# Tail of the expert slot pipeline: later down-projection chunks in the last two slots, and the final hidden half split into quarters

A Trainium2 kernel in raw Bass, reviewed for correctness before it was run.

## The reference

~~~python
import numpy as np
import jax
import jax.numpy as jnp
def _softmax(x, axis=-1):
    return jax.nn.softmax(x, axis=axis)
def _gelu(x):
    return jax.nn.gelu(x, approximate=True)
def _silu(x):
    return jax.nn.silu(x)
def _sigmoid(x):
    return jax.nn.sigmoid(x)
def _layernorm(x, axis=-1, eps=1e-05):
    m = jnp.mean(x, axis=axis, keepdims=True)
    v = jnp.var(x, axis=axis, keepdims=True)
    return (x - m) / jnp.sqrt(v + eps)
def _scatter_add(tgt, idx, src, axis=0):
    return tgt.at[idx].add(src)
def _segment_sum(src, seg, n):
    return jax.ops.segment_sum(src, seg, n)
kernel_name = 'mk_vit_tower_cls_d1_tok_img1024_r4_cda388'
def setup_inputs(seed: int=0):
    np.random.seed(seed)
    _w = jnp.asarray
    def _rec_inputs():
        import jax
        import jax.numpy as jnp
        _rk = jax.random.key(seed)
        x = -0.00016672 + 0.999947 * jax.random.normal(jax.random.fold_in(_rk, 1), (32, 3, 96, 96), jnp.float32)
        cls_tok = 0.02 * jax.random.normal(jax.random.fold_in(_rk, 5), (1, 1, 256), jnp.float32)
        return (x, cls_tok)
    x, cls_tok = _rec_inputs()
    def _L0_tok_setup():
        import jax, jax.numpy as jnp
        import numpy as np
        PATCH = 16
        key = jax.random.key(seed)
        k1, k2, k3 = jax.random.split(key, 3)
        B, C, H, Wd = (64, 3, 96, 96)
        patch_dim = C * PATCH * PATCH
        embed_dim = 256
        x = jax.random.normal(k1, (B, C, H, Wd), dtype=jnp.float32)
        W = jax.random.normal(k2, (embed_dim, patch_dim), dtype=jnp.float32) * patch_dim ** (-0.5)
        b = jax.random.normal(k3, (embed_dim,), dtype=jnp.float32) * 0.01
        return {'x': x, 'W': W, 'b': b}
    _L0_tok_all = _L0_tok_setup()
    _L0_tok_in = {k: v for k, v in _L0_tok_all.items() if k in ('W', 'b')}
    del _L0_tok_all
    def _L0_attn_setup():
        import jax, jax.numpy as jnp
        import numpy as np
        B, S, D, H = (4, 512, 256, 4)
        HD = D // H
        def _reference_tuple_inner(hidden_states, Wq, Wk, Wv, Wo, bo, betas, mem, z):
            b, s, d = hidden_states.shape
            h = betas.shape[1]
            hd = d // h
            def split(x):
                return x.reshape(b, s, h, hd).transpose(0, 2, 1, 3)
            q = split(hidden_states @ Wq.T)
            k = split(hidden_states @ Wk.T)
            v = split(hidden_states @ Wv.T)
            aw = jnp.einsum('bhqd,bhkd->bhqk', q, k)
            causal = jnp.tril(jnp.ones((s, s), bool))
            aw = jnp.where(causal, aw, jnp.finfo(aw.dtype).min)
            p = jax.nn.softmax(aw, axis=-1)
            attn = jnp.einsum('bhqk,bhkd->bhqd', p, v)
            sq = jax.nn.elu(q) + 1.0
            sk = jax.nn.elu(k) + 1.0
            A_mem = jnp.einsum('bhsd,hde->bhse', sq, mem) / (jnp.einsum('bhsd,hdo->bhso', sq, z) + 1e-06)
            g = jax.nn.sigmoid(betas)
            out = g * A_mem + (1.0 - g) * attn
            delta = jnp.einsum('bhsd,hde->bhse', sk, mem) / (jnp.einsum('bhsd,hdo->bhso', sk, z) + 1e-06)
            mem_new = mem + jnp.einsum('bhsd,bhse->hde', sk, v - delta) / b
            z_new = z + jnp.mean(jnp.sum(sk, axis=2), axis=0)[:, :, None]
            out = out.transpose(0, 2, 1, 3).reshape(b, s, d)
            out = out @ Wo.T + bo
            return (out, mem_new, z_new)
        key = jax.random.key(seed)
        ks = jax.random.split(key, 6)
        s = 0.02
        return {'hidden_states': jax.random.normal(ks[0], (B, S, D), jnp.float32), 'Wq': jax.random.normal(ks[1], (D, D), jnp.float32) * s, 'Wk': jax.random.normal(ks[2], (D, D), jnp.float32) * s, 'Wv': jax.random.normal(ks[3], (D, D), jnp.float32) * s, 'Wo': jax.random.normal(ks[4], (D, D), jnp.float32) * s, 'bo': jnp.zeros((D,), jnp.float32), 'betas': jax.random.normal(ks[5], (1, H, 1, 1), jnp.float32), 'mem': jnp.zeros((H, HD, HD), jnp.float32), 'z': jnp.zeros((H, HD, 1), jnp.float32)}
    _L0_attn_all = _L0_attn_setup()
    _L0_attn_in = {k: v for k, v in _L0_attn_all.items() if k in ('Wq', 'Wk', 'Wv', 'Wo', 'bo', 'betas', 'mem', 'z')}
    del _L0_attn_all
    def _L0_ffn_setup():
        import jax, jax.numpy as jnp
        import numpy as np
        D_MODEL = 256
        N_EXPERTS = 8
        TOP_K = 2
        HIDDEN = 4 * D_MODEL
        key = jax.random.key(seed)
        ks = jax.random.split(key, 6)
        B, S = (2, 512)
        x = jax.random.normal(ks[0], (B, S, D_MODEL), dtype=jnp.float32)
        shared_w1 = jax.random.normal(ks[1], (HIDDEN, D_MODEL), dtype=jnp.float32) * 0.02
        shared_w2 = jax.random.normal(ks[2], (D_MODEL, HIDDEN), dtype=jnp.float32) * 0.02
        experts_w1 = jax.random.normal(ks[3], (N_EXPERTS, HIDDEN, D_MODEL), dtype=jnp.float32) * 0.02
        experts_w2 = jax.random.normal(ks[4], (N_EXPERTS, D_MODEL, HIDDEN), dtype=jnp.float32) * 0.02
        gate_w = jax.random.normal(ks[5], (N_EXPERTS, D_MODEL), dtype=jnp.float32) * 0.02
        return {'x': x, 'shared_w1': shared_w1, 'shared_w2': shared_w2, 'experts_w1': experts_w1, 'experts_w2': experts_w2, 'gate_w': gate_w}
    _L0_ffn_all = _L0_ffn_setup()
    _L0_ffn_in = {k: v for k, v in _L0_ffn_all.items() if k in ('shared_w1', 'shared_w2', 'experts_w1', 'experts_w2', 'gate_w')}
    del _L0_ffn_all
    return {'x': x, 'cls_tok': cls_tok, 'L0_tok_W': _L0_tok_in['W'], 'L0_tok_b': _L0_tok_in['b'], 'L0_attn_Wq': _L0_attn_in['Wq'], 'L0_attn_Wk': _L0_attn_in['Wk'], 'L0_attn_Wv': _L0_attn_in['Wv'], 'L0_attn_Wo': _L0_attn_in['Wo'], 'L0_attn_bo': _L0_attn_in['bo'], 'L0_attn_betas': _L0_attn_in['betas'], 'L0_attn_mem': _L0_attn_in['mem'], 'L0_attn_z': _L0_attn_in['z'], 'L0_ffn_shared_w1': _L0_ffn_in['shared_w1'], 'L0_ffn_shared_w2': _L0_ffn_in['shared_w2'], 'L0_ffn_experts_w1': _L0_ffn_in['experts_w1'], 'L0_ffn_experts_w2': _L0_ffn_in['experts_w2'], 'L0_ffn_gate_w': _L0_ffn_in['gate_w']}
def reference(x, cls_tok, L0_tok_W, L0_tok_b, L0_attn_Wq, L0_attn_Wk, L0_attn_Wv, L0_attn_Wo, L0_attn_bo, L0_attn_betas, L0_attn_mem, L0_attn_z, L0_ffn_shared_w1, L0_ffn_shared_w2, L0_ffn_experts_w1, L0_ffn_experts_w2, L0_ffn_gate_w):
    import jax
    import jax.numpy as jnp
    def _L0_tok_ref(x, W, b):
        import jax, jax.numpy as jnp
        import numpy as np
        PATCH = 16
        B, C, H, Wd = x.shape
        ph = pw = PATCH
        gh, gw = (H // ph, Wd // pw)
        patches = x.reshape(B, C, gh, ph, gw, pw)
        patches = patches.transpose(0, 2, 4, 1, 3, 5).reshape(B, gh * gw, C * ph * pw)
        out = jnp.einsum('bnp,dp->bnd', patches, W) + b
        return out
    def _L0_attn_ref(hidden_states, Wq, Wk, Wv, Wo, bo, betas, mem, z):
        import jax, jax.numpy as jnp
        import numpy as np
        B, S, D, H = (4, 512, 256, 4)
        HD = D // H
        def _reference_tuple_inner(hidden_states, Wq, Wk, Wv, Wo, bo, betas, mem, z):
            b, s, d = hidden_states.shape
            h = betas.shape[1]
            hd = d // h
            def split(x):
                return x.reshape(b, s, h, hd).transpose(0, 2, 1, 3)
            q = split(hidden_states @ Wq.T)
            k = split(hidden_states @ Wk.T)
            v = split(hidden_states @ Wv.T)
            aw = jnp.einsum('bhqd,bhkd->bhqk', q, k)
            causal = jnp.tril(jnp.ones((s, s), bool))
            aw = jnp.where(causal, aw, jnp.finfo(aw.dtype).min)
            p = jax.nn.softmax(aw, axis=-1)
            attn = jnp.einsum('bhqk,bhkd->bhqd', p, v)
            sq = jax.nn.elu(q) + 1.0
            sk = jax.nn.elu(k) + 1.0
            A_mem = jnp.einsum('bhsd,hde->bhse', sq, mem) / (jnp.einsum('bhsd,hdo->bhso', sq, z) + 1e-06)
            g = jax.nn.sigmoid(betas)
            out = g * A_mem + (1.0 - g) * attn
            delta = jnp.einsum('bhsd,hde->bhse', sk, mem) / (jnp.einsum('bhsd,hdo->bhso', sk, z) + 1e-06)
            mem_new = mem + jnp.einsum('bhsd,bhse->hde', sk, v - delta) / b
            z_new = z + jnp.mean(jnp.sum(sk, axis=2), axis=0)[:, :, None]
            out = out.transpose(0, 2, 1, 3).reshape(b, s, d)
            out = out @ Wo.T + bo
            return (out, mem_new, z_new)
        return _reference_tuple_inner(hidden_states, Wq, Wk, Wv, Wo, bo, betas, mem, z)[0]
    def _L0_ffn_ref(x, shared_w1, shared_w2, experts_w1, experts_w2, gate_w):
        import jax, jax.numpy as jnp
        import numpy as np
        D_MODEL = 256
        N_EXPERTS = 8
        TOP_K = 2
        HIDDEN = 4 * D_MODEL
        B, S, D = x.shape
        T = B * S
        x_flat = x.reshape(T, D)
        shared = jnp.einsum('td,dh->th', x_flat, shared_w1.T)
        shared = jnp.einsum('th,hd->td', jax.nn.silu(shared), shared_w2.T)
        gate_logits = x_flat @ gate_w.T
        top_k_gates, top_k_idx = jax.lax.top_k(gate_logits, TOP_K)
        top_k_gates = jax.nn.softmax(top_k_gates, axis=1)
        gates = jnp.zeros((T, N_EXPERTS), dtype=x.dtype)
        gates = gates.at[jnp.arange(T)[:, None], top_k_idx].set(top_k_gates)
        h = jnp.einsum('td,ehd->teh', x_flat, experts_w1)
        expert_out = jnp.einsum('teh,edh->ted', jax.nn.silu(h), experts_w2)
        selected = jnp.einsum('ted,te->td', expert_out, gates)
        return (shared + selected).reshape(B, S, D)
    h = _L0_tok_ref(x, L0_tok_W, L0_tok_b)
    h = jnp.concatenate([jnp.broadcast_to(cls_tok, (h.shape[0], 1, h.shape[2])), h], axis=1)
    h = h + _L0_attn_ref(_layernorm(h, axis=-1), L0_attn_Wq, L0_attn_Wk, L0_attn_Wv, L0_attn_Wo, L0_attn_bo, L0_attn_betas, L0_attn_mem, L0_attn_z)
    h = h + _L0_ffn_ref(_layernorm(h, axis=-1), L0_ffn_shared_w1, L0_ffn_shared_w2, L0_ffn_experts_w1, L0_ffn_experts_w2, L0_ffn_gate_w)
    return h
_drawn_inputs = setup_inputs
def setup_inputs(seed=0):
    import zlib
    import numpy as np
    out = dict(_drawn_inputs(seed))
    spreads = {'L0_attn_bo': (0.0, 2.0), 'L0_attn_mem': (0.0, 0.1), 'L0_attn_z': (0.0, 0.1)}
    factors = {'cls_tok': 60.097,
     'L0_attn_Wk': 64.0,
     'L0_attn_Wv': 64.0,
     'L0_ffn_shared_w1': 8.0,
     'L0_ffn_shared_w2': 8.0,
     'L0_ffn_experts_w1': 23.279,
     'L0_ffn_experts_w2': 8.0,
     'L0_ffn_gate_w': 22.898}
    for name, (base, spread) in spreads.items():
        noise = np.random.default_rng([zlib.crc32(name.encode()), seed]).standard_normal(out[name].shape)
        drawn = base * np.exp(spread * noise) if base else spread * noise
        out[name] = jnp.asarray(drawn.astype(out[name].dtype))
    for name, factor in factors.items():
        out[name] = (out[name] * factor).astype(out[name].dtype)
    return out
~~~

## The kernel before

This version passed the check below.

Parts that the change does not touch are left out, as marked.

~~~python
from contextlib import ExitStack
import concourse.bass as bass
from concourse import mybir
ALU = mybir.AluOpType
ACT = mybir.ActivationFunctionType
F32 = mybir.dt.float32
F16 = mybir.dt.float16
U32 = mybir.dt.uint32
I32 = mybir.dt.int32
AX_X = mybir.AxisListType.X
P = 128
IMAGES, SEQ, D = 32, 37, 256
PER_TILE = 3
T = PER_TILE * SEQ
NT = -(-IMAGES // PER_TILE)
TOKENS = IMAGES * SEQ
LAST = TOKENS - (NT - 1) * T
HEADS, HD = 4, 64
KC = D // P
PATCH = 768
PC = PATCH // P
EXPERTS, HIDDEN = 8, 1024
HC = HIDDEN // P
SLOT_TILES = (2 * TOKENS + EXPERTS * (P - 1)) // P
EPS = 1e-5
ROUND = 1.5 * 2.0 ** 23
X_SCALE, W_SCALE, H_SCALE, G_SCALE = 64.0, 64.0, 16.0, 2.0 ** 14
CHUNK = 1024
CHUNKS = 4
UP_CHUNKS = 2
ACT_HI = 8
EW = CHUNKS * 2 * CHUNK
STAGES = 6
EARLY = 4
EMBED_PARTS = 3
WARM = 37
RING = 7
PATCH_RING = 3
ROWS = 4
POOL_ROWS = 5
DVE_XLN = (0, 1, 2, NT - 2)
PRODUCTS = ((0, 0, 0), (0, 0, 1), (0, 1, 0), (0, 1, 1), (1, 0, 0), (1, 0, 1))
UNITS = 10
UNIT = -(-TOKENS // UNITS)
def build(nc, patches, w_embed, embed_bias, w_qk, w_v, w_o, out_bias, betas, mem_z, w_ffn, w_gate,
          ident, ident16, causal, before, valid, token_id, dummy_id, lower, iota, steps, out):
    x_rows = nc.dram_tensor("x_rows", [NT * T, 2 * D], F16, kind="Internal").ap()
    with ExitStack() as ctx:
        def sb(name, shape, dt=F32):
            return ctx.enter_context(nc.sbuf_tensor(name, shape, dt))
        def sem(name):
            return ctx.enter_context(nc.semaphore(name))
        bank = [ctx.enter_context(nc.psum_tensor(f"bank{i}", [P, 512], F32)) for i in range(8)]
# ... lines 54 to 102 left out
        PATCH_CHUNK = EARLY * CHUNKS + used[0] // CHUNK
# ... lines 104 to 216 left out
        beta_exp = sem("beta_exp")
        mem_scaled = sem("mem_scaled")
        gate_hi = sem("gate_hi")
        gate_pair_ready = sem("gate_pair_ready")
        ones_ready = sem("ones_ready")
        dve_step = sem("dve_step")
        members_ready = sem("members_ready")
        ranks_ready = sem("ranks_ready")
        tile_values_ready = sem("tile_values_ready")
        tables_ready = sem("tables_ready")
        inverse_ready = sem("inverse_ready")
        slots_known = sem("slots_known")
        experts_known = sem("experts_known")
        proj_hi = sem("proj_hi")
        proj_lo = sem("proj_lo")
        w_hi = sem("w_hi")
        w_lo = sem("w_lo")
        slot_rows_in = [sem(f"slot_rows_in{i}") for i in range(4)]
        x_turned = sem("x_turned")
        x_t_ready = sem("x_t_ready")
        hid_ready = sem("hid_ready")
        hid_acted = sem("hid_acted")
        hi_ready = sem("hi_ready")
        lo_ready = sem("lo_ready")
        y_ready = sem("y_ready")
        y_half = sem("y_half")
        y_scaled = sem("y_scaled")
        shared_out = [sem(f"shared_out{i}") for i in range(3)]
        added = sem("added")
        def staged(eng, c):
            eng.wait_ge(stage_in[c % STAGES], 16 * (c // STAGES + 1))
        NCHUNK = (EXPERTS + 1) * CHUNKS
        STEPS = NT + 5
        STEP_CHUNKS = [0, 0, 0, 1, 1, 1, 1, 1, 1, 1, 1, 1]
        STEP_CHUNKS += [0] * (STEPS - len(STEP_CHUNKS))
        FRONT_CHUNKS = sum(STEP_CHUNKS)
        DRAIN_CHUNKS = 4
        assert FRONT_CHUNKS + DRAIN_CHUNKS <= EARLY * CHUNKS
        def chunks_at(step):
            if not 0 <= step < STEPS:
                return range(0)
            first = sum(STEP_CHUNKS[:step])
            return range(first, first + STEP_CHUNKS[step])
        LATE_SHARED = [0, 0, 0, 0, 1, 1, 1, 2, 2, 2]
        LATE_SLOT = [2, 2, 2, 2, 2, 2, 2]
        LATE_COUNTS = LATE_SHARED + LATE_SLOT
        assert FRONT_CHUNKS + DRAIN_CHUNKS + sum(LATE_COUNTS) == NCHUNK
        def late_at(n):
            if n >= len(LATE_COUNTS):
# ... lines 266 to 281 left out
        def embed_bank(t):
            if t == 1:
                return bank[1][0:T, D:2 * D]
            return bank[3 if t == 2 else 4][0:T, 0:D]
        def y_place(j):
            return 2 if j == SLOT_TILES - 1 else j % 2
        block = ctx.enter_context(nc.Block())
        def rows_bank(t):
            return bank[3] if t < NT - 3 else bank[0]
        def logits_in(t):
            at = bank[1] if t <= NT - 7 else bank[6]
            return at[0:T, D:D + 2 * EXPERTS]
        def up_bank(n, half_):
            return 1 + 4 * half_ if n < UNITS else 2 * (n % 2) + half_
        def down_bank(n):
# ... lines 297 to 304 left out
        def _(sp):
# ... lines 306 to 318 left out
            for part_ in range(EMBED_PARTS):
                each = PC // EMBED_PARTS
                sp.dma_start(s_we[:, part_ * each:(part_ + 1) * each].rearrange("p a b -> p (a b)"),
                             w_embed[:, part_ * each * D:(part_ + 1) * each * D]
                             ).then_inc(embed_in[part_], 16)
            sp.dma_start(s_eb[0:T], embed_bias).then_inc(bias_in, 16)
            load_patches(1)
# ... lines 326 to 331 left out
            for dst, src in ((s_causal[0:T], causal), (s_id, ident), (s_beta, betas),
                             (s_mem_z.rearrange("p a b -> p (a b)"), mem_z),
                             (s_wo.rearrange("p a b -> p (a b)"), w_o),
                             (s_wg.rearrange("p a b -> p (a b)"), w_gate)):
                sp.dma_start(dst, src).then_inc(attn_in, 16)
            load_patches(4)
            for dst, src in ((s_before[0:T], before), (s_valid[0:T], valid), (s_tid[0:T], token_id),
                             (s_dummy[:], dummy_id), (s_lower[0:T], lower), (s_iota[:], iota),
                             (s_steps[0:T], steps)):
                sp.dma_start(dst, src).then_inc(route_in, 16)
            sp.wait_ge(dummy_zero, 1)
            sp.dma_start(out[TOKENS:TOKENS + P], y[:, 2]).then_inc(dummy_out, 16)
# ... lines 344 to 361 left out
        def _(pe):
# ... lines 363 to 482 left out
            def logits(t):
# ... lines 484 to 499 left out
                mm.then_inc(logits_ready, 1)
            def turn(src):
                for q in range(4):
                    mm = nc.tensor.transpose(bank[4][:].bitcast(F16)[:, q * P:(q + 1) * P],
# ... lines 504 to 528 left out
            def shared_down(n, half_):
                pe.wait_ge(lo_ready, 2 * n + half_ + 1)
                if half_ == 0:
                    if n == 0:
# ... lines 533 to 589 left out
            turn_xln(s)
            mix_values(s - 3)
            def ranks():
                pe.wait_ge(members_ready, 1)
                pe.wait_ge(attn_ready, NT)
                pe.wait_ge(route_in, 7 * 16)
                pe.wait_ge(ones_ready, 1)
                flat = bank[7][0:T, 0:(NT + 1) * 8]
                nc.tensor.matmul(flat, s_before[0:T, :], member[0:T].rearrange("p a b -> p (a b)"),
                                 start=True, stop=False)
                for t in range(NT):
                    later = flat[:, (t + 1) * 8:].rearrange("p (a b) -> p a b", b=8)
                    src = member[0:T, t:t + 1, :].broadcast_to([T, NT - t, 8])
                    mm = nc.tensor.matmul(later, ones[0:T, :], src, start=False, stop=(t == NT - 1))
                mm.then_inc(ranks_ready, 1)
            def inverse():
                pe.wait_ge(tables_ready, 1)
                pe.wait_ge(tile_values_ready, 1)
                for a in range(2 * NT):
                    mm = nc.tensor.matmul(bank[7][:, 0:5 * SLOT_TILES], in_row[0:T, a],
                                          in_tile[0:T, a].rearrange("p c b -> p (c b)"),
                                          start=(a == 0), stop=(a == 2 * NT - 1))
                mm.then_inc(inverse_ready, 1)
            def narrow_chunk(n, b, base, c):
                if c % 4 == 0:
                    pe.wait_ge(lo_ready, 2 * n + c // 4 + 1)
                at = base + 2 * KC * CHUNK + c * 2 * D
                for hid, w in ((hid_hi, 0), (hid_hi, 1), (hid_lo, 0)):
                    mm = nc.tensor.matmul(bank[5 + b][:, 0:D], hid[:, b, c * P:(c + 1) * P],
                                          weights[:, bass.ds(at + w * D, D)],
                                          start=(c == 0 and hid is hid_hi and w == 0),
                                          stop=(c == HC - 1 and hid is hid_lo))
                if c == HC - 1:
                    mm.then_inc(y_ready, 1)
            turn_prob(NT - 4)
            turn_rows(NT - 7)
            project_qk(NT - 2)
            logits(NT - 7)
            turn_attn(NT - 5)
            scores(NT - 3)
            project_v(NT - 2)
            project_out(NT - 5)
            turn_xln(NT - 1)
            mix_values(NT - 4)
            turn_rows(NT - 6)
            turn_prob(NT - 3)
            logits(NT - 6)
            project_qk(NT - 1)
            turn_attn(NT - 4)
# ... lines 639 to 684 left out
            base_of = {}
            def know(j):
                base_of[j] = nc.values_load_multi_w_load_instructions(
                    expert_of[0:1, j:j + 1], engines=[mybir.EngineType.PE], min_val=EW, max_val=EXPERTS * EW,
                    skip_runtime_bounds_check_because="an expert's number is clamped to 1..EXPERTS where "
                                                      "expert_of is written")[1][0]
            def rows_of(j):
                pe.wait_ge(slot_rows_in[j % 4], 16 * (j // 4 + 1))
                if j == 0:
                    pe.wait_ge(h2_ready, NT)
                turn(slot_rows[:, j % 4])
            shared_down(UNITS - 2, 0)
            rows_of(0)
            shared_down(UNITS - 2, 1)
            pe.wait_ge(experts_known, 1)
            know(0)
            know(1)
            def up_chunk(n, b, m, base, c):
                o = bank[2 * b + c // 4][:, c % 4 * P:c % 4 * P + m]
                col = c * P
                for k in range(KC):
                    for w, x in ((0, 0), (0, 1), (1, 0)):
                        mm = nc.tensor.matmul(
                            o, weights[:, bass.ds(base + 2 * k * CHUNK + 2 * (col - col % D)
                                                  + w * D + col % D, P)],
                            x_t[:, b, (2 * x + k) * P:(2 * x + k) * P + m],
                            start=(k == 0 and w + x == 0), stop=(k == 1 and w == 1))
                if c % 4 == 3:
                    mm.then_inc(hid_ready, 1)
            def down_chunk(n, b, m, base, c):
                if c % 4 == 0:
                    pe.wait_ge(lo_ready, 2 * n + c // 4 + 1)
                at = base + 2 * KC * CHUNK + c * 2 * D
                nc.tensor.matmul(bank[5 + b][0:m, :], hid_hi[:, b, c * P:c * P + m],
                                 weights[:, bass.ds(at, 2 * D)], start=(c == 0), stop=False)
                mm = nc.tensor.matmul(bank[5 + b][0:m, 0:D], hid_lo[:, b, c * P:c * P + m],
                                      weights[:, bass.ds(at, D)], start=False, stop=(c == HC - 1))
                if c == HC - 1:
                    mm.then_inc(y_ready, 1)
            def first_slot():
                wait_split(pe, CHUNKS + UP_CHUNKS)
                n = UNITS
                pe.wait_ge(x_t_ready, 1)
                for c in range(HC):
                    up_chunk(n, 0, P, base_of[0], c)
                    if c == 5:
                        rows_of(1)
                    if c % 4 == 0:
                        pe.wait_ge(lo_ready, 2 * (UNITS - 1) + c // 4 + 1)
                    if c == 0:
                        pe.wait_ge(y_scaled, UNITS - 2)
                    shared_chunk(UNITS - 1, c)
                pe.wait_ge(y_scaled, UNITS - 1)
            def slot_step(j):
                this_expert, last_expert = base_of[j], base_of[j - 1]
                if j < EXPERTS:
                    wait_split(pe, (j + 1) * CHUNKS + UP_CHUNKS)
                n, b = UNITS + j, j % 2
                pe.wait_ge(x_t_ready, j + 1)
                for c in range(HC):
                    up_chunk(n, b, P, this_expert, c)
                    if c == 4 and j + 1 < SLOT_TILES:
                        rows_of(j + 1)
                        know(j + 1)
                    if c == 0 and j <= EXPERTS:
                        wait_split(pe, (j + 1) * CHUNKS)
                    down_chunk(n - 1, 1 - b, P, last_expert, c)
            def last_slot(j):
                this_expert, last_expert = base_of[j], base_of[j - 1]
                n, b = UNITS + j, j % 2
                pe.wait_ge(x_t_ready, j + 1)
                for c in range(HC):
                    up_chunk(n, b, P, this_expert, c)
                    if c < HC // 2:
                        narrow_chunk(n - 1, 1 - b, last_expert, 2 * c)
                        narrow_chunk(n - 1, 1 - b, last_expert, 2 * c + 1)
            first_slot()
            for j in range(1, SLOT_TILES - 1):
                slot_step(j)
            last_slot(SLOT_TILES - 1)
            for c in range(HC):
                narrow_chunk(UNITS + SLOT_TILES - 1, (SLOT_TILES - 1) % 2, base_of[SLOT_TILES - 1], c)
        @block.scalar
        def _(act):
            def exps(t):
                act.wait_ge(max_ready, t + 1)
                if t >= 2:
                    act.wait_ge(prob_turned, t - 1)
                for hd in range(HEADS):
                    src = bank[7 * (hd % 2)][0:T, (hd // 2) * T:(hd // 2 + 1) * T]
                    top_ = 2 * (hd % 2) + hd // 2
                    last = nc.scalar.activation(prob[0:T, t % 2, hd * T:(hd + 1) * T], src, ACT.Exp,
                                                bias=neg_max[0:T, t % 2, top_:top_ + 1])
                last.then_inc(prob_ready, 1)
            def copy_xln_t(t):
                act.wait_ge(xln_turned, t + 1)
                if t >= 2:
                    act.wait_ge(v_ready, t - 1)
                nc.scalar.copy(xln_t[:, t % 2], bank[1][:].bitcast(F16)[:, 0:512].rearrange(
                    "p (a b) -> p a b", b=128)[:, :, 0:T]).then_inc(xln_t_ready, 1)
            def copy_prob_t(t):
                act.wait_ge(prob_turned, t + 1)
                if t >= 2:
                    act.wait_ge(mixed_ready, t - 1)
# ... lines 789 to 801 left out
            def copy_qk(t):
# ... lines 803 to 805 left out
                nc.scalar.mul(qk_t[:, t % 2].rearrange("p a b -> p (a b)"),
                              bank[5][:, 0:4 * T], 1.0 / (X_SCALE * W_SCALE)).then_inc(qk_copied, 1)
            def copy_v(t):
                act.wait_ge(v_ready, t + 1)
                if t >= 3:
                    act.wait_ge(mixed_ready, t - 2)
                nc.scalar.mul(v[0:T, t % 3, :, 0:HD],
                              bank[6][0:T, 0:D].rearrange("p (a b) -> p a b", b=HD),
                              1.0 / (X_SCALE * W_SCALE)).then_inc(v_copied, 1)
            def tanh_q(t):
                act.wait_ge(qk_copied, t + 1)
                if t >= 2:
                    act.wait_ge(sq_ready, t - 1)
                nc.scalar.activation(q_den[:, t % 2].rearrange("p a b -> p (a b)"),
                                     qk_t[:, t % 2, 0:2].rearrange("p a b -> p (a b)"),
                                     ACT.Tanh, scale=0.5).then_inc(q_tanh_ready, 1)
                act.wait_ge(q_tanh_ready, t + 1)
                nc.scalar.activation(q_den[:, t % 2].rearrange("p a b -> p (a b)"),
                                     q_den[:, t % 2].rearrange("p a b -> p (a b)"),
                                     ACT.Copy, scale=-0.5, bias=0.5).then_inc(q_den_ready, 1)
            def split_hi(c):
                staged(act, c)
                nc.scalar.mul(hi_of(c), staged_of(c), W_SCALE).then_inc(w_hi, 1)
            def norm1(t):
                act.wait_ge(rstd1, t + 1)
# ... lines 831 to 854 left out
            def tanh_gaps():
                act.wait_ge(gap_ready, 1)
                nc.scalar.activation(gate_gap[0:T, 1], gate_gap[0:T, 0],
                                     ACT.Tanh, scale=0.5 / (X_SCALE * W_SCALE)).then_inc(gap_tanh, 1)
            def silu_half(n, m, half_):
                act.wait_ge(hid_ready, 2 * n + half_ + 1)
                if n >= 1:
                    act.wait_ge(lo_ready, 2 * n + half_ - 1)
                d_ = act_out[:, half_].rearrange("p (a b) -> p a b", b=P)[:, :, 0:m]
                s_ = bank[up_bank(n, half_)][:].rearrange("p (a b) -> p a b", b=P)[:, :, 0:m]
                nc.scalar.activation(d_, s_, ACT.Silu,
                                     scale=1.0 / (X_SCALE * W_SCALE)).then_inc(hid_acted, 1)
            def hidden_hi(n, half_):
                m = tokens_of(n) if n < UNITS else P
                act.wait_ge(hid_acted, 2 * n + half_ + 1)
# ... lines 870 to 872 left out
                dst = hid_hi[:, n % 2, half_ * 512:half_ * 512 + 512].rearrange("p (a b) -> p a b", b=P)[:, :, 0:m]
                nc.scalar.mul(dst, src, H_SCALE).then_inc(hi_ready, 1)
            def shared_silu(n, half_):
                silu_half(n, tokens_of(n), half_)
            act.wait_ge(w_qk_in, 16)
            nc.scalar.mul(w_qk16[:, :, 0], qk_stage, W_SCALE).then_inc(proj_hi, 1)
            act.wait_ge(w_v_in, 16)
            nc.scalar.mul(w_v16[:, :, 0], v_stage, W_SCALE).then_inc(proj_hi, 1)
            for s in range(NT + 1):
                if s == 2:
                    act.wait_ge(attn_in, 6 * 16)
                    nc.scalar.activation(keep[:, HEADS:], s_beta, ACT.Exp,
                                         scale=-1.0).then_inc(beta_exp, 1)
                    nc.scalar.mul(gate_pair[:, :, 0], s_wg, W_SCALE).then_inc(gate_hi, 1)
                if 0 <= s - 3:
                    copy_prob_t(s - 3)
# ... lines 889 to 934 left out
            copy_x2_t(NT - 4)
            hidden_hi(0, 1)
            drain_hi(0)
            copy_attn_t(NT - 2)
# ... lines 939 to 941 left out
            copy_attn_t(NT - 1)
            hidden_hi(1, 0)
            shared_silu(1, 1)
            hidden_hi(1, 1)
            copy_x2_t(NT - 3)
            drain_hi(2)
# ... lines 948 to 950 left out
            copy_x2_t(NT - 2)
            hidden_hi(2, 0)
            shared_silu(2, 1)
            copy_x2_t(NT - 1)
            hidden_hi(2, 1)
            shared_silu(3, 0)
            hidden_hi(3, 0)
            shared_silu(3, 1)
            hidden_hi(3, 1)
            drain_hi(3)
            for n in range(4, UNITS):
                for half_ in range(2):
                    shared_silu(n, half_)
                    hidden_hi(n, half_)
                if n == 4:
                    tanh_gaps()
                if n == 5:
                    act.wait_ge(wo_ready, NT)
                    act.wait_ge(logits_ready, NT)
                    act.wait_ge(row_lo_ready, NT)
                    for q in range(4):
                        act.wait_ge(h2_stored[q], 16 * len(range(q, NT, 4)))
                if n < UNITS - 1:
                    late_hi(n)
            copy_x_t(0)
            late_hi(UNITS - 1)
            for j in range(SLOT_TILES - 1):
                silu_half(UNITS + j, P, 0)
                if j < ACT_HI:
                    hidden_hi(UNITS + j, 0)
                copy_x_t(j + 1)
                silu_half(UNITS + j, P, 1)
                if j < ACT_HI:
                    hidden_hi(UNITS + j, 1)
                late_hi(UNITS + j)
            for half_ in range(2):
                silu_half(UNITS + SLOT_TILES - 1, P, half_)
                if half_ == 0:
                    hidden_hi(UNITS + SLOT_TILES - 1, 0)
        @block.gpsimd
        def _(pool):
            steps_done = [0]
            def link(ins):
                steps_done[0] += 1
                ins.then_inc(pool_step, 1)
                pool.wait_ge(pool_step, steps_done[0])
            def inv_std(t, src, done, slot):
                pool.wait_ge(src, t + 1)
                v_, y_ = var_eps[0:T, slot:slot + 1], newton[0:T, 0, slot:slot + 1]
                t_, a_ = newton[0:T, 1, slot:slot + 1], newton[0:T, 2, slot:slot + 1]
                link(nc.gpsimd.tensor_scalar_add(v_, mv[0:T, slot, 1:2], EPS))
                link(nc.gpsimd.tensor_tensor(y_, v_, half[0:T, 0:1], ALU.pow))
                link(nc.gpsimd.tensor_scalar(t_, y_, y_, v_, ALU.mult, ALU.mult))
                link(nc.gpsimd.tensor_scalar(a_, t_, -3.0, y_, ALU.add, ALU.mult))
                nc.gpsimd.tensor_scalar(rstd[0:T, slot:slot + 1], a_, -0.5 * X_SCALE, None, ALU.mult)
                nc.gpsimd.tensor_scalar(shift[0:T, slot:slot + 1], a_, mv[0:T, slot, 0:1], 0.5 * X_SCALE,
                                        ALU.mult, ALU.mult).then_inc(done, 1)
            def inv_std_pair(t1, t2):
                pool.wait_ge(stats1, t1 + 1)
                pool.wait_ge(stats2, t2 + 1)
                at = slice(2 * (t1 % 2), 2 * (t1 % 2) + 2)
                v_, y_, z_, n_ = var_eps[0:T, at], newton[0:T, 0, at], newton[0:T, 1, at], newton[0:T, 2, at]
                link(nc.gpsimd.tensor_scalar_add(v_, mv[0:T, at, 1], EPS))
                link(nc.gpsimd.tensor_tensor(y_, v_, half[0:T], ALU.pow))
                link(nc.gpsimd.tensor_tensor(z_, y_, y_, ALU.mult))
                link(nc.gpsimd.tensor_tensor(z_, z_, v_, ALU.mult))
                link(nc.gpsimd.tensor_scalar(z_, z_, 0.5 * X_SCALE, -1.5 * X_SCALE, ALU.mult, ALU.add))
                link(nc.gpsimd.tensor_tensor(n_, z_, y_, ALU.mult))
                nc.gpsimd.tensor_tensor(shift[0:T, at], n_, mv[0:T, at, 0], ALU.mult).then_inc(rstd1, 1)
                nc.gpsimd.tensor_scalar(rstd[0:T, at], n_, -1.0, None, ALU.mult).then_inc(rstd2, 1)
            def last_root(t):
                slot = 2 * (t % 2) + 1
# ... lines 1023 to 1032 left out
            def xln_lo(t):
                pool.wait_ge(xln_ready, t + 1)
                pool.wait_ge(xln_lo_ready, t)
                nc.gpsimd.tensor_tensor(xln_pair[0:T, t % 2, D:], xln[0:T, t % 2], xln_pair[0:T, t % 2, 0:D],
                                        ALU.subtract).then_inc(xln_lo_ready, 1)
            def row_lo(t):
                pool.wait_ge(row_hi_ready, t + 1)
                nc.gpsimd.tensor_tensor(rows[0:T, t % ROWS, D:2 * D], xln2[0:T, t % 2],
                                        rows[0:T, t % ROWS, 0:D], ALU.subtract).then_inc(row_lo_ready, 1)
            nc.gpsimd.memset(ones[:], 1.0).then_inc(ones_ready, 1)
            link(nc.gpsimd.memset(half[:], -0.5))
# ... lines 1044 to 1093 left out
            for j in range(SLOT_TILES):
# ... lines 1095 to 1099 left out
                nc.gpsimd.indirect_dma_start(
                    out=out, out_offset=bass.IndirectOffsetOnAxis(ap=add_id[:, j:j + 1], axis=0),
                    in_=y[:, y_place(j)], in_offset=None, compute_op=ALU.add).then_inc(added, 16)
        @block.vector
        def _(dve):
# ... lines 1105 to 1109 left out
            def max_score(t):
# ... lines 1111 to 1116 left out
                last.then_inc(max_ready, 1)
            def layer_stats(src, slot, done):
                link(nc.vector.bn_stats(stats[0:T, slot % 2], src))
                nc.vector.bn_aggr(mv[0:T, slot], stats[0:T, slot % 2]).then_inc(done, 1)
# ... lines 1121 to 1163 left out
            def residual(t):
# ... lines 1165 to 1172 left out
                layer_stats(h2[0:T, t % 4], 2 * (t % 2) + 1, stats2)
            def proj_lo_of(n, dst, src):
                dve.wait_ge(proj_hi, n + 1)
                nc.vector.scalar_tensor_tensor(out=dst[:, :, 1], in0=src, scalar=W_SCALE, in1=dst[:, :, 0],
                                               op0=ALU.mult, op1=ALU.subtract).then_inc(proj_lo, 1)
            def xln_lo(t):
                dve.wait_ge(xln_ready, t + 1)
                dve.wait_ge(xln_lo_ready, t)
                nc.vector.tensor_tensor(xln_pair[0:T, t % 2, D:], xln[0:T, t % 2], xln_pair[0:T, t % 2, 0:D],
                                        ALU.subtract).then_inc(xln_lo_ready, 1)
            def last_inv_std(t):
                slot = 2 * (t % 2) + 1
# ... lines 1185 to 1192 left out
            def row_lo(t):
# ... lines 1194 to 1196 left out
                nc.vector.tensor_tensor(rows[0:T, t % ROWS, D:2 * D], xln2[0:T, t % 2],
                                        rows[0:T, t % ROWS, 0:D],
                                        ALU.subtract).then_inc(row_lo_ready, 1)
            logit = sb("logit", [P, 8])
            def top2(t):
# ... lines 1202 to 1207 left out
            def gaps():
                dve.wait_ge(top_done, NT)
                nc.vector.tensor_tensor(gate_gap[0:T, 0].rearrange("p (a b) -> p a b", b=1),
                                        top[0:T, :, 1:2], top[0:T, :, 0:1],
                                        ALU.subtract).then_inc(gap_ready, 1)
            def split_hidden(n, b, m, half_):
                dve.wait_ge(hid_acted, 2 * n + half_ + 1)
                if n >= 2 and half_ == 0:
# ... lines 1216 to 1220 left out
                if n >= UNITS + ACT_HI and (n < UNITS + SLOT_TILES - 1 or half_):
                    nc.vector.tensor_scalar(four(hid_hi), src, H_SCALE, None, ALU.mult).then_inc(hi_ready, 1)
                dve.wait_ge(hi_ready, 2 * n + half_ + 1)
                nc.vector.scalar_tensor_tensor(out=four(hid_lo), in0=src, scalar=H_SCALE,
                                               in1=four(hid_hi), op0=ALU.mult,
                                               op1=ALU.subtract).then_inc(lo_ready, 1)
            def split_lo(c):
                dve.wait_ge(w_hi, c + 1)
                nc.vector.scalar_tensor_tensor(out=lo_of(c), in0=staged_of(c), scalar=W_SCALE,
                                               in1=hi_of(c), op0=ALU.mult,
                                               op1=ALU.subtract).then_inc(w_lo, 1)
            dve.wait_ge(bias_in, 16)
            for s in range(NT + 1):
# ... lines 1234 to 1261 left out
                if s == 2:
# ... lines 1263 to 1281 left out
                    nc.vector.scalar_tensor_tensor(out=gate_pair[:, :, 1], in0=s_wg, scalar=W_SCALE,
                                                   in1=gate_pair[:, :, 0], op0=ALU.mult,
                                                   op1=ALU.subtract).then_inc(gate_pair_ready, 1)
                if 0 <= s - 3 and s < NT - 1:
                    combine(s - 3)
# ... lines 1287 to 1385 left out
            def slot_tables():
# ... lines 1387 to 1396 left out
                link(nc.vector.tensor_scalar(slot_gate[:], gate_sum[:],
                                             1.0 / (G_SCALE * H_SCALE * W_SCALE), None, ALU.mult))
            def output(n, b, m, dst, scale):
                dve.wait_ge(y_ready, n + 1)
                nc.vector.tensor_scalar(dst, bank[5 + b][0:m, 0:D], scale, None,
                                        ALU.mult).then_inc(y_half, 1)
                dve.wait_ge(y_half, n - UNITS + 1)
                nc.vector.scalar_tensor_tensor(out=dst, in0=bank[5 + b][0:m, D:2 * D], scalar=scale,
                                               in1=dst, op0=ALU.mult, op1=ALU.add).then_inc(y_scaled, 1)
            def last_y(j):
                n = UNITS + j
                dve.wait_ge(y_ready, n + 1)
                nc.vector.tensor_scalar(y[:, y_place(j)], bank[5 + j % 2][:, 0:D], slot_gate[:, j:j + 1], None,
                                        ALU.mult).then_inc(y_scaled, 1)
            def shared_y(n):
# ... lines 1412 to 1415 left out
                nc.vector.tensor_scalar(y[0:m, n % 3], bank[down_bank(n)][0:m, 0:D],
                                        1.0 / (H_SCALE * W_SCALE), None, ALU.mult).then_inc(y_scaled, 1)
            def drain_lo(n):
                split_lo(FRONT_CHUNKS + n)
# ... lines 1420 to 1476 left out
            fill_rows(1)
            late_lo(5)
            shared_lo(7, 0)
            shared_lo(7, 1)
            shared_y(6)
            late_lo(6)
            slot_tables()
            shared_lo(8, 0)
            shared_lo(8, 1)
            shared_y(7)
            late_lo(7)
            shared_lo(9, 0)
            shared_lo(9, 1)
            shared_y(8)
            late_lo(8)
            late_lo(9)
            def slot_y(j):
                output(UNITS + j, j % 2, P, y[:, j % 2], slot_gate[:, j:j + 1])
            for j in range(SLOT_TILES - 1):
                split_hidden(UNITS + j, j % 2, P, 0)
                if j == 0:
                    shared_y(UNITS - 1)
                elif j >= ACT_HI:
                    dve.wait_ge(added, 16 * (j - 2))
                    slot_y(j - 1)
                split_hidden(UNITS + j, j % 2, P, 1)
                if j == 1:
                    late_lo(UNITS + j)
                    for q in range(3):
                        dve.wait_ge(shared_out[q], 16 * len(range(q, UNITS, 3)))
                if 1 <= j < ACT_HI:
                    if j >= 3:
                        dve.wait_ge(added, 16 * (j - 2))
                    slot_y(j - 1)
                if j != 1:
                    late_lo(UNITS + j)
            j = SLOT_TILES - 1
            dve.wait_ge(added, 16 * (j - 2))
            last_y(j - 1)
            split_hidden(UNITS + j, j % 2, P, 0)
            split_hidden(UNITS + j, j % 2, P, 1)
            last_y(SLOT_TILES - 1)
def kernel(x, cls_tok, L0_tok_W, L0_tok_b, L0_attn_Wq, L0_attn_Wk, L0_attn_Wv, L0_attn_Wo, L0_attn_bo,
           L0_attn_betas, L0_attn_mem, L0_attn_z, L0_ffn_shared_w1, L0_ffn_shared_w2,
           L0_ffn_experts_w1, L0_ffn_experts_w2, L0_ffn_gate_w):
    import ml_dtypes
    import numpy as np
    import concourse.bacc as bacc
    from concourse.bass_utils import run_bass_kernel_spmd
    f32 = np.float32
    def fold(w):
        k, n = w.shape
        return w.reshape(k // P, P, n).transpose(1, 0, 2).reshape(P, -1)
    px = np.asarray(x).reshape(IMAGES, 3, 6, 16, 6, 16).transpose(0, 2, 4, 1, 3, 5).reshape(IMAGES, 36, PATCH)
    padded = np.zeros((NT * PER_TILE, SEQ, PATCH), f32)
    padded[:IMAGES, 1:] = px
    patches = padded.reshape(NT, T, PC, P).transpose(0, 3, 2, 1).reshape(NT, P, PC * T)
    eb = np.concatenate([np.asarray(cls_tok).reshape(1, D), np.broadcast_to(L0_tok_b, (SEQ - 1, D))])
    embed_bias = np.concatenate([eb] * PER_TILE)
    wq, wk = np.asarray(L0_attn_Wq).T, np.asarray(L0_attn_Wk).T
    turned = np.arange(D).reshape(HEADS, HD)[:, ::-1].reshape(-1)
    w_qk = np.concatenate([wq[:, turned], wk[:, turned]], axis=1)
    mem = np.zeros((P, KC, P), f32)
    z = np.zeros((P, KC, 2), f32)
    for hd in range(HEADS):
        at = slice(HD * (hd % 2), HD * (hd % 2) + HD)
        mem[at, hd // 2, at] = np.asarray(L0_attn_mem)[hd, ::-1]
        z[at, hd // 2, hd % 2] = np.asarray(L0_attn_z)[hd, ::-1, 0]
    w1 = np.concatenate([np.asarray(L0_ffn_shared_w1)[None], np.asarray(L0_ffn_experts_w1)])
    w2 = np.concatenate([np.asarray(L0_ffn_shared_w2)[None], np.asarray(L0_ffn_experts_w2)])
    n = EXPERTS + 1
    w1 = w1.transpose(0, 2, 1).reshape(n, KC, P, HIDDEN).transpose(0, 2, 1, 3).reshape(n, P, KC * HIDDEN)
    w2 = w2.transpose(0, 2, 1).reshape(n, HC, P, D).transpose(0, 2, 1, 3).reshape(n, P, HC * D)
    tok = np.arange(T)
    same = tok[:, None] // SEQ == tok[None, :] // SEQ
    causal = np.where(same & (tok[None, :] <= tok[:, None]), 0.0, -1e30)
    causal = np.concatenate([causal, causal], axis=1).astype(ml_dtypes.bfloat16)
    dummy_id = (TOKENS + np.arange(P, dtype=f32))[:, None]
    token_id = (np.arange(NT)[None, :] * T + tok[:, None]).astype(f32)
    valid = (token_id < TOKENS).astype(f32)
    steps = (P * np.arange(10)).astype(f32)
    steps[0] = -1.0
    ins = dict(
# ... lines 1560 to 1565 left out
        ident=np.eye(P, dtype=f32), ident16=np.eye(P, dtype=np.float16), causal=causal,
        before=(tok[:, None] < tok[None, :]).astype(np.float16), valid=valid, token_id=token_id,
        dummy_id=dummy_id,
        lower=np.broadcast_to((np.arange(8)[None, :] < np.arange(8)[:, None]).astype(f32), (T, 8, 8)),
# ... lines 1570 to 1572 left out
    for name, a in ins.items():
        a = np.ascontiguousarray(a)
        arrays[f"in_{name}"] = a
        args[name] = nc.dram_tensor(f"in_{name}", a.shape, mybir.dt.from_np(a.dtype), kind="ExternalInput").ap()
    out = nc.dram_tensor("out_rows", (TOKENS + P, D), F32, kind="ExternalOutput").ap()
# ... lines 1578 to 1581 left out
~~~

## The change

The change shortens the tail of the expert phase. The last two slots share a `late_slot` body that runs the previous slot's narrow down-projection one up-chunk later, so the tensor engine has matmuls to run while the hidden values are prepared. The second hidden half of the final slot is handed over in two 256-column parts through `last_up`, `last_acted`, `last_hi` and `last_lo`. SiLU, splitting and down-projection can then start before the whole half is done.

~~~diff
--- before.py
+++ after.py
@@ -237,8 +237,12 @@
         hid_ready = sem("hid_ready")
         hid_acted = sem("hid_acted")
         hi_ready = sem("hi_ready")
         lo_ready = sem("lo_ready")
+        last_up = sem("last_up")
+        last_acted = sem("last_acted")
+        last_hi = sem("last_hi")
+        last_lo = sem("last_lo")
         y_ready = sem("y_ready")
         y_half = sem("y_half")
         y_scaled = sem("y_scaled")
         shared_out = [sem(f"shared_out{i}") for i in range(3)]
@@ -610,9 +614,12 @@
                                           in_tile[0:T, a].rearrange("p c b -> p (c b)"),
                                           start=(a == 0), stop=(a == 2 * NT - 1))
                 mm.then_inc(inverse_ready, 1)
             def narrow_chunk(n, b, base, c):
-                if c % 4 == 0:
+                if n == UNITS + SLOT_TILES - 1 and c >= 4:
+                    if c % 2 == 0:
+                        pe.wait_ge(last_lo, c // 2 - 1)
+                elif c % 4 == 0:
                     pe.wait_ge(lo_ready, 2 * n + c // 4 + 1)
                 at = base + 2 * KC * CHUNK + c * 2 * D
                 for hid, w in ((hid_hi, 0), (hid_hi, 1), (hid_lo, 0)):
                     mm = nc.tensor.matmul(bank[5 + b][:, 0:D], hid[:, b, c * P:(c + 1) * P],
@@ -708,9 +715,12 @@
                             o, weights[:, bass.ds(base + 2 * k * CHUNK + 2 * (col - col % D)
                                                   + w * D + col % D, P)],
                             x_t[:, b, (2 * x + k) * P:(2 * x + k) * P + m],
                             start=(k == 0 and w + x == 0), stop=(k == 1 and w == 1))
-                if c % 4 == 3:
+                if n == UNITS + SLOT_TILES - 1 and c >= 4:
+                    if c % 2 == 1:
+                        mm.then_inc(last_up, 1)
+                elif c % 4 == 3:
                     mm.then_inc(hid_ready, 1)
             def down_chunk(n, b, m, base, c):
                 if c % 4 == 0:
                     pe.wait_ge(lo_ready, 2 * n + c // 4 + 1)
@@ -748,21 +758,25 @@
                         know(j + 1)
                     if c == 0 and j <= EXPERTS:
                         wait_split(pe, (j + 1) * CHUNKS)
                     down_chunk(n - 1, 1 - b, P, last_expert, c)
-            def last_slot(j):
+            def late_slot(j):
                 this_expert, last_expert = base_of[j], base_of[j - 1]
                 n, b = UNITS + j, j % 2
                 pe.wait_ge(x_t_ready, j + 1)
                 for c in range(HC):
                     up_chunk(n, b, P, this_expert, c)
-                    if c < HC // 2:
-                        narrow_chunk(n - 1, 1 - b, last_expert, 2 * c)
-                        narrow_chunk(n - 1, 1 - b, last_expert, 2 * c + 1)
+                    if 1 <= c <= HC // 2:
+                        narrow_chunk(n - 1, 1 - b, last_expert, 2 * c - 2)
+                        narrow_chunk(n - 1, 1 - b, last_expert, 2 * c - 1)
+                    if c == HC // 2 and j + 1 < SLOT_TILES:
+                        rows_of(j + 1)
+                        know(j + 1)
             first_slot()
-            for j in range(1, SLOT_TILES - 1):
+            for j in range(1, SLOT_TILES - 2):
                 slot_step(j)
-            last_slot(SLOT_TILES - 1)
+            late_slot(SLOT_TILES - 2)
+            late_slot(SLOT_TILES - 1)
             for c in range(HC):
                 narrow_chunk(UNITS + SLOT_TILES - 1, (SLOT_TILES - 1) % 2, base_of[SLOT_TILES - 1], c)
         @block.scalar
         def _(act):
@@ -982,12 +996,20 @@
                 silu_half(UNITS + j, P, 1)
                 if j < ACT_HI:
                     hidden_hi(UNITS + j, 1)
                 late_hi(UNITS + j)
-            for half_ in range(2):
-                silu_half(UNITS + SLOT_TILES - 1, P, half_)
-                if half_ == 0:
-                    hidden_hi(UNITS + SLOT_TILES - 1, 0)
+            def last_silu(part_):
+                n = UNITS + SLOT_TILES - 1
+                act.wait_ge(last_up, part_ + 1)
+                if part_ == 0:
+                    act.wait_ge(lo_ready, 2 * n)
+                at = slice(part_ * 2 * P, part_ * 2 * P + 2 * P)
+                nc.scalar.activation(act_out[:, 1, at], bank[up_bank(n, 1)][:, at], ACT.Silu,
+                                     scale=1.0 / (X_SCALE * W_SCALE)).then_inc(last_acted, 1)
+            silu_half(UNITS + SLOT_TILES - 1, P, 0)
+            hidden_hi(UNITS + SLOT_TILES - 1, 0)
+            last_silu(0)
+            last_silu(1)
         @block.gpsimd
         def _(pool):
             steps_done = [0]
             def link(ins):
@@ -1497,9 +1519,12 @@
                 if j == 0:
                     shared_y(UNITS - 1)
                 elif j >= ACT_HI:
                     dve.wait_ge(added, 16 * (j - 2))
-                    slot_y(j - 1)
+                    if j == SLOT_TILES - 2:
+                        last_y(j - 1)
+                    else:
+                        slot_y(j - 1)
                 split_hidden(UNITS + j, j % 2, P, 1)
                 if j == 1:
                     late_lo(UNITS + j)
                     for q in range(3):
@@ -1513,9 +1538,17 @@
             j = SLOT_TILES - 1
             dve.wait_ge(added, 16 * (j - 2))
             last_y(j - 1)
             split_hidden(UNITS + j, j % 2, P, 0)
-            split_hidden(UNITS + j, j % 2, P, 1)
+            for part_ in range(2):
+                at = slice(512 + part_ * 2 * P, 512 + part_ * 2 * P + 2 * P)
+                src = act_out[:, 1, part_ * 2 * P:part_ * 2 * P + 2 * P]
+                dve.wait_ge(last_acted, part_ + 1)
+                nc.vector.tensor_scalar(hid_hi[:, j % 2, at], src, H_SCALE, None, ALU.mult).then_inc(last_hi, 1)
+                dve.wait_ge(last_hi, part_ + 1)
+                nc.vector.scalar_tensor_tensor(out=hid_lo[:, j % 2, at], in0=src, scalar=H_SCALE,
+                                               in1=hid_hi[:, j % 2, at], op0=ALU.mult,
+                                               op1=ALU.subtract).then_inc(last_lo, 1)
             last_y(SLOT_TILES - 1)
 def kernel(x, cls_tok, L0_tok_W, L0_tok_b, L0_attn_Wq, L0_attn_Wk, L0_attn_Wv, L0_attn_Wo, L0_attn_bo,
            L0_attn_betas, L0_attn_mem, L0_attn_z, L0_ffn_shared_w1, L0_ffn_shared_w2,
            L0_ffn_experts_w1, L0_ffn_experts_w2, L0_ffn_gate_w):
~~~

## The check

The check is the build for the chip, then a run in the instruction-level simulator with its race detector on. The run must end, and the outputs must be finite and agree with the reference within bounds. The ways it can end:

A. it passes
B. a data race: two accesses to the same memory (SBUF, PSUM or DRAM) that nothing orders, a PSUM bank conflict among them
C. a semaphore race: a wait that different increments can meet, or an increment or clear that is not ordered with a wait and can change what the wait sees
D. deadlock or hang: instructions wait on each other for ever, whether the build finds the cycle, the simulator stops, or the run times out
E. NaN or inf turns up in an output or on the way
F. wrong values: finite, but they differ from the reference by more than the check allows
G. a read of memory that was never written or still holds another tile's data, or an access out of bounds
H. the build refuses the kernel: no space, an operand or instruction that the hardware rules do not allow, or a check of the builder such as low-precision accumulation
I. the chip stops the program with an error

## The review, before the run

Constants: NT = 11, SLOT_TILES = 26, UNITS = 10, ACT_HI = 8. The last slot is j = 25 (n = 35), and `late_slot` runs for j = 24 and 25.

**`hi_ready`, least trusted.** Two engines increment it. For n = 18..34 the vector engine increments it in `split_hidden`. For (35, half 0) the scalar engine does, in `hidden_hi(UNITS + SLOT_TILES - 1, 0)`. In `split_hidden(34, 1)` the vector engine issues the high-part write that brings the count to 70, then runs `dve.wait_ge(hi_ready, 2 * n + half_ + 1)`, which is a wait for 70. That wait is sound only if the scalar increment for (35, 0) cannot arrive earlier.

- Before: `last_slot(25)` ran narrow chunks 4 and 5 at c = 2. Chunk 4 waits `lo_ready` 70, so PE had seen `split_hidden(34, 1)` finish before `up_chunk` c = 3 raised `hid_ready` to 71. The scalar increment was ordered through PE.
- After: `if 1 <= c <= HC // 2` moves chunk 4 to c = 3, behind `up_chunk(…, 3)`. When `hid_ready` becomes 71, PE has waited only for `lo_ready` 69 (chunk 0).
- `silu_half(35, 0)` waits `hid_ready` 71 and `lo_ready` 2·35−1 = 69. `hidden_hi` adds its own `hid_acted` 71 and, in lines not shown, presumably `y_ready` 34. PE raises that in slot 24. None of these follows the vector engine's (34, 1) step.

With the count at 69, the scalar increment can supply the 70th, and the vector wait can pass before its own `hid_hi` write lands. Likely timing hides this: slot 25 reaches c = 3 microseconds after `hid_ready` 70. A detector that follows ordering still sees an increment unordered with a wait. `xln_lo` waits `xln_lo_ready, t` before incrementing on either engine, the kind of guard missing here.

**PSUM bank 3.** `up_bank(35, 1)` is 3. `last_silu(0)` starts after c = 5 and reads columns 0:256. PE goes straight on to c = 6 and 7, writing columns 256:512 of the same bank and partitions. The columns are disjoint but nothing orders the two. The Trainium skill's PSUM page calls a tensor write against a scalar read in one bank and quadrant a collision even at disjoint columns. This is a second real suspicion, but it comes later in the run than the `hi_ready` increment.

**Checked and found safe.**
- `last_up` reaches 1 at c = 5 and 2 at c = 7; the scalar engine waits 1 and 2.
- `last_acted`, `last_hi` and `last_lo` each have one producer. Narrow chunks 4 and 6 wait `last_lo` 1 and 2.
- No remaining wait needs `lo_ready`, `hi_ready` or `hid_ready` 72; `narrow_chunk`, `silu_half` and `split_hidden` for (35, 1) were all replaced.
- `act_out[:, 1]`: `last_silu(0)` waits `lo_ready` 70, so its readers for n = 34 are done.
- `hid_hi` and `hid_lo[:, 1, 512:]`: `last_y(24)` has already waited `y_ready` 35, so slot 23's matmuls are done.
- Banks 5 and 6: narrow 23 follows `lo_ready` 67, after `slot_y(21)`. Narrow 24 follows 69, after `slot_y(22)`. Narrow 25 follows 71, after `last_y(23)`.
- Slot 23 is now narrow, summing all three products into columns 0:D, and iteration 24 uses `last_y(23)`. `y_scaled` still rises once; no later `output` waits on `y_half`.
- `y[:, 1]` for j = 23: `added` 16·22 covers the add of j = 21.
- Bank 4: `rows_of(25)` follows `x_t_ready` 25. Slot 25 waits 26.
- Deadlock: slot 24's narrow chunks need `lo_ready` 67 and 68, whose inputs come from slot 23. `y_ready` 34 comes at c = 4, before any PE wait that depends on `last_y(23)`.
- Slices: 512 + 256·part matches chunks 4–5 and 6–7. The arithmetic is unchanged.

Chances: A 0.12, B 0.25, C 0.56, D 0.02, E 0.005, F 0.02, G 0.01, H 0.01, I 0.005.

Forecast: C

## The result

The version failed with a semaphore race.

~~~text
SemaphoreRace: Activation (I-11336) increments semaphore 198:hi_ready from 70 to 71 and is not ordered after DVE (I-13025)'s wait for it >= 70, which can be met by DVE (I-13023) (incremented it to 70) and also by this update: on hardware the wait may pass after either.
~~~

## The repair

A later version passed the same check. Against the failing version:

~~~diff
--- before.py
+++ after.py
@@ -701,19 +701,20 @@
                     pe.wait_ge(h2_ready, NT)
                 turn(slot_rows[:, j % 4])
             shared_down(UNITS - 2, 0)
             rows_of(0)
             shared_down(UNITS - 2, 1)
             pe.wait_ge(experts_known, 1)
             know(0)
             know(1)
             def up_chunk(n, b, m, base, c):
-                o = bank[2 * b + c // 4][:, c % 4 * P:c % 4 * P + m]
+                to = bank[4] if n == UNITS + SLOT_TILES - 1 and c >= 6 else bank[2 * b + c // 4]
+                o = to[:, c % 4 * P:c % 4 * P + m]
                 col = c * P
                 for k in range(KC):
                     for w, x in ((0, 0), (0, 1), (1, 0)):
                         mm = nc.tensor.matmul(
                             o, weights[:, bass.ds(base + 2 * k * CHUNK + 2 * (col - col % D)
                                                   + w * D + col % D, P)],
                             x_t[:, b, (2 * x + k) * P:(2 * x + k) * P + m],
                             start=(k == 0 and w + x == 0), stop=(k == 1 and w == 1))
                 if n == UNITS + SLOT_TILES - 1 and c >= 4:
@@ -994,24 +995,23 @@
                     hidden_hi(UNITS + j, 0)
                 copy_x_t(j + 1)
                 silu_half(UNITS + j, P, 1)
                 if j < ACT_HI:
                     hidden_hi(UNITS + j, 1)
                 late_hi(UNITS + j)
             def last_silu(part_):
                 n = UNITS + SLOT_TILES - 1
                 act.wait_ge(last_up, part_ + 1)
-                if part_ == 0:
-                    act.wait_ge(lo_ready, 2 * n)
                 at = slice(part_ * 2 * P, part_ * 2 * P + 2 * P)
-                nc.scalar.activation(act_out[:, 1, at], bank[up_bank(n, 1)][:, at], ACT.Silu,
+                nc.scalar.activation(act_out[:, 1, at], bank[4 if part_ else up_bank(n, 1)][:, at], ACT.Silu,
                                      scale=1.0 / (X_SCALE * W_SCALE)).then_inc(last_acted, 1)
             silu_half(UNITS + SLOT_TILES - 1, P, 0)
+            act.wait_ge(lo_ready, 2 * (UNITS + SLOT_TILES - 1))
             hidden_hi(UNITS + SLOT_TILES - 1, 0)
             last_silu(0)
             last_silu(1)
         @block.gpsimd
         def _(pool):
             steps_done = [0]
             def link(ins):
                 steps_done[0] += 1
                 ins.then_inc(pool_step, 1)
~~~

## Which parts matter

Each of these was run through the same check:

- only the part of the repair at lines 710 to 710 (from `o = bank[2 * b + c // 4][:, c % 4 * P:c % 4 * P + m]`) of the failing version: failed with a semaphore race, as before
- only the part of the repair at lines 1003 to 1009 (from `if part_ == 0:`) of the failing version: failed with a data race ("PsumBankConflict: PSUM bank conflict (core 0): Activation READ(bank3) and the earlier PE WRITE(bank3) both use PSUM bank 3, partitions 0-31, and nothing orders them: the earlier instruction is PE instruction #3304 and engine Activation is only synchronized with PE instructions through #3295. Two engines may not access one 2048-byte PSUM bank within the same 32-partition quadrant at the same time, reads included and whether or not their bytes overlap (here partitions 0-127 on PE and 0-127 on Activation): the bank is one single-ported RAM per partition and")

## Why

**Fault.** `hi_ready` is one counter incremented by two engines. With SLOT_TILES = 26 and UNITS = 10, the last slot is n = 35. In n = 34 the vector engine makes both increments in `split_hidden`. In n = 35 the scalar engine makes the first, in `hidden_hi(UNITS + SLOT_TILES - 1, 0)`.

In `split_hidden(34, 1)` the vector engine writes the high part, taking the count to 70. It then runs `dve.wait_ge(hi_ready, 2 * n + half_ + 1)`, a wait for 2·34 + 1 + 1 = 70. The scalar increment for (35, 0) takes the count to 71. These values match the message: "increments semaphore 198:hi_ready from 70 to 71 and is not ordered after DVE (I-13025)'s wait for it >= 70". If the scalar increment arrives with the count at 69, it supplies the 70 itself.

**What ordered them before.** The tensor engine carried the order.
- The old `last_slot` ran narrow chunks 4 and 5 of n = 34 after `up_chunk` c = 2. Chunk 4 waits `lo_ready` 70, which comes after the vector wait.
- Only then did `up_chunk` c = 3 raise `hid_ready` to 71, which `silu_half(35, 0)` waits for.

The new `if 1 <= c <= HC // 2` moves chunk 4 behind `up_chunk` c = 3. When `hid_ready` reaches 71, the tensor engine has waited only for `lo_ready` 69, at chunk 0. `silu_half(35, 0)` itself also waits `lo_ready` only to 2·35 − 1 = 69. Some lines of `hidden_hi` are left out, but the run shows that they do not order this increment after that wait.

**Repair.** The deciding line is `act.wait_ge(lo_ready, 2 * (UNITS + SLOT_TILES - 1))`, placed before `hidden_hi`. `lo_ready` reaches 70 by the last instruction of `split_hidden(34, 1)`, which the vector engine issues after its wait for `hi_ready` 70. The scalar increment therefore cannot happen until that wait has passed. This is a real ordering and not a way round the check. The same wait stood inside `last_silu(0)`, after the increment. Moving it earlier on the same engine still protects `act_out[:, 1]`.

**The bank lines.** They have nothing to do with the reported race. The part at line 710 alone still fails with the semaphore race.

They cure a second fault. `last_silu(0)` reads bank 3 after c = 5, while the tensor engine writes c = 6 and 7 into the other columns of bank 3. With only lines 1003 to 1009 applied, the semaphore race is gone and the run stops on "Activation READ(bank3) and the earlier PE WRITE(bank3)". That part already sends part 1's read to bank 4, so the bank 3 reader is part 0, whose read is the same as in the failing version.

Sending c = 6 and 7 to bank 4 and reading part 1 there separates the two engines. Bank 4 is free by then: `turn` for slot 25 wrote it earlier, and the tensor engine waits `x_t_ready` 26 before slot 25's up chunks. Both halves of the bank change are needed together, since the writer and the reader must name the same bank.

**Not settled.** The failing version stopped at the semaphore race, so the bank conflict was never reported for it unmodified. No run shows the moved wait alone with both reads left on bank 3; by the code it would meet the same conflict (not run).

## On a chip

The semaphore race could do harm: if the wait passes early, the `hid_lo` instruction may read `hid_hi` before the preceding vector write is visible, and the Trainium skill's page "VectorE: DVE Perf Modes" says that a same-engine read after a write is not safe without a semaphore. A stale read would give wrong values with no error, but the early pass needs the vector engine to be late between `lo_ready` 69 and 70, for example held at `dve.wait_ge(added, 16 * (j - 2))`; no chip run shows how often that occurs. The bank 3 overlap is a separate hazard on the chip.

## The review in hindsight

The review forecast C and named the exact race. The deciding step was to ask which engine makes each increment of `hi_ready` and then trace what ordered the scalar increment after the vector wait in both versions. It found that chunk 4's wait for `lo_ready` 70 had slipped behind the `up_chunk` that raises `hid_ready` to 71. It also named the bank 3 conflict as a second suspicion, and the run of lines 1003 to 1009 alone confirms that one.

One sentence was not worked out: "Likely timing hides this: slot 25 reaches c = 3 microseconds after `hid_ready` 70". Between the two halves of n = 34 the vector engine also runs `dve.wait_ge(added, 16 * (j - 2))` and `last_y(j - 1)`. Its second half can therefore lag for reasons that `hid_ready` does not measure. This did not affect the forecast.

## What to carry to other kernels

When a change reorders work on one engine, list the semaphore waits that moved and ask which orderings between two other engines passed through them. Where two engines increment one counter, check at each handover that the new engine's increment is ordered after every earlier wait on that counter that it could meet, or after all the increments that such a wait counts, whichever engine makes that wait. When a half-bank handover is split into parts, check that the writer of the next part does not share a PSUM bank with the reader of the previous one unless something orders the two, since disjoint columns do not help.
